# A change to a kernel

A Trainium2 kernel in raw Bass. Each change is traced through the code before it is run; then its result is given, and at the end why.

## The inputs

From the reference program:

~~~python
kernel_name = 'mk_macaron_d2_jaxref_r8_ec32c8'
~~~

The reference program's inputs, by name, type and shape:

~~~text
L0_attn_x: float32 [16, 256, 128]
L0_attn_Wq: float32 [128, 128]
L0_attn_Wk: float32 [128, 128]
L0_attn_Wv: float32 [128, 128]
L0_attn_Wbeta: float32 [16, 128]
L0_attn_bbeta: float32 [16]
L0_attn_Wmix: float32 [16, 128]
L0_attn_bmix: float32 [16]
L0_attn_Wgate: float32 [8, 128]
L0_attn_bgate: float32 [8]
L0_attn_Wout: float32 [128, 128]
L0_attn_bout: float32 [128]
L0_attn_ln_g: float32 [128]
L0_attn_ln_b: float32 [128]
L0_ffn_CB: float32 [128, 128]
L0_ffn_SCB: float32 [128]
L0_ffn_bias: float32 [128]
L1_attn_Wk: float32 [128, 128]
L1_attn_bk: float32 [128]
L1_attn_gk: float32 [128]
L1_attn_betak: float32 [128]
L1_attn_Wq: float32 [128, 128]
L1_attn_bq: float32 [128]
L1_attn_gq: float32 [128]
L1_attn_betaq: float32 [128]
L1_attn_Wv: float32 [128, 128]
L1_attn_bv: float32 [128]
L1_attn_gv: float32 [128]
L1_attn_betav: float32 [128]
L1_ffn_Wq: float32 [128, 128]
L1_ffn_bq: float32 [128]
L1_ffn_Wk: float32 [128, 128]
L1_ffn_bk: float32 [128]
L1_ffn_Wv: float32 [128, 128]
L1_ffn_bv: float32 [128]
L1_ffn_Wo: float32 [128, 128]
L1_ffn_bo: float32 [128]
L1_ffn_router_w: float32 [128, 1]
L1_ffn_router_b: float32 [1]
L1_ffn_W1: float32 [4, 128, 512]
L1_ffn_b1: float32 [4, 512]
L1_ffn_W2: float32 [4, 512, 128]
L1_ffn_b2: float32 [4, 128]
L1_ffn_ln1_g: float32 [128]
L1_ffn_ln1_b: float32 [128]
L1_ffn_ln2_g: float32 [128]
L1_ffn_ln2_b: float32 [128]
~~~

## The kernel

This version passes the check below. Parts that the changes do not touch are left out, as marked.

~~~python
from contextlib import ExitStack
import numpy as np
import concourse.bass as bass
from concourse import mybir
ALU = mybir.AluOpType
ACT = mybir.ActivationFunctionType
AX_X = mybir.AxisListType.X
F32 = mybir.dt.float32
BF16 = mybir.dt.bfloat16
I32 = mybir.dt.int32
P = 128
SEQS, T = 16, 256
TILES = SEQS * T // P
TP = 4
N = TP * P
PAIRS = TILES // TP
# ... lines 17 to 19 left out
FF, EXPERTS = 512, 4
# ... lines 21 to 24 left out
CK = 64
# ... lines 26 to 35 left out
BLOCKS = EXPERTS + OVER
# ... lines 37 to 43 left out
PACK = {}
# ... lines 45 to 57 left out
def uses(b, n, on, name=None):
    done = {"pre": 1, "main": 0, "post": -1}
    k, count = 0, None
    for item, stage in ORDER[b]:
        if isinstance(n, int):
            k += min(max(n + done[stage], 0), PAIRS)
        else:
            k += done[stage]
    for item, stage in ORDER[b]:
# ... lines 67 to 69 left out
        k += 1 if name and count is None and on[stage] else 0
    k = k if name is None else count
    return k if isinstance(n, int) else n * len(ORDER[b]) + k
def later(count):
    return not isinstance(count, int) or count > 0
# ... lines 75 to 85 left out
def program(nc, x, pack, rows, w1, w2, out):
    with ExitStack() as ctx:
# ... lines 88 to 94 left out
        X = sb("X", [P, TILES, P])
        W = sb("W", [P, PACKED])
# ... lines 97 to 102 left out
        st = sb("st", [P, TP, 6])
        mv = sb("mv", [P, TP, 2])
        ve = sb("ve", [P, TP])
        rs = sb("rs", [P, TP])
        minus = [sb(f"minus{i}", [P, TP]) for i in range(3)]
        off = [sb(f"off{i}", [P, TP]) for i in range(3)]
# ... lines 109 to 130 left out
        with ExitStack() as early:
            FY = [sb(f"FY{i}", [P, TP, P], scope=early) for i in range(2)]
# ... lines 133 to 219 left out
        WD = WK[:, :].rearrange("p (b r) -> p b r", b=OVER)
# ... lines 221 to 225 left out
        before = sb("before", [P, EXPERTS + 1])
# ... lines 227 to 251 left out
        dif12, mean12, var12 = (sb(f"{k}12", [P, 12]) for k in ("dif", "mean", "var"))
# ... lines 253 to 264 left out
        base = [(k + 1) // 2 * PAIRS for k in range(len(PHASES) + 1)]
        class F:
            link = sem("tokens_link")
            var = sem("tokens_var")
            rstd = sem("tokens_rstd")
            norm = sem("tokens_norm")
# ... lines 271 to 274 left out
        class L:
# ... lines 276 to 280 left out
            var = sem("lin_var")
            rstd = sem("lin_rstd")
            norm = sem("lin_norm")
# ... lines 284 to 309 left out
        class A:
# ... lines 311 to 317 left out
            var = sem("heads_var")
            rstd = sem("heads_rstd")
            norm = sem("heads_norm")
# ... lines 321 to 331 left out
            mid = sem("heads_mid")
# ... lines 333 to 362 left out
        class E:
# ... lines 364 to 383 left out
            acc = sem("exp_acc")
            var = sem("exp_var")
            rstd = sem("exp_rstd")
            norm = sem("exp_norm")
            g = sem("exp_g")
            b = sem("exp_b")
        class V:
            link_b = sem("attn_link_b")
            proj = sem("attn_proj")
            biased = sem("attn_biased")
            var12 = sem("attn_var12")
            rstd12 = sem("attn_rstd12")
            norm12 = sem("attn_norm12")
            g = sem("attn_g")
            kqv = sem("attn_kqv")
            kqT = sem("attn_kqT")
            kqc = sem("attn_kqc")
            s = sem("attn_s")
            nmx = sem("attn_nmx")
            e = sem("attn_e")
            pT = sem("attn_pT")
            pc = sem("attn_pc")
            av = sem("attn_av")
            yx = sem("attn_yx")
            sumr = sem("attn_sumr")
        TOLD = 2 * PAIRS
        schedule, runs, xp = [], {}, 1
        for name in PHASES:
# ... lines 412 to 418 stand in the diff
            dve.memset(tick[:, :], 0.0)
# ... lines 420 to 425 stand in the diff
                last = dve.tensor_scalar(dst(t), src(t), mv_[:, t, 0:1], rs_[:, t:t + 1], ALU.subtract, ALU.mult)
            return last
        LEADS = {"linear": {(PAIRS, i): i - 2 for i in range(PAIRS - 1)},
                 "experts": {(PAIRS + 2, 28): -2, (PAIRS + 3, 8): -1}}
        def nothing(n, i):
            pass
        def ahead(n):
            return (bank[6], bank[7], bank[6], bank[7]) if n >= 0 else (bank[0],) * 4
        def linear_steps(engine, step, between):
            step(-2, 0, True, False, False, False)
            step(-1, 1, True, True, False, False)
            step(0, 0, True, True, True, False)
            for n in range(1, PAIRS + 1):
                step(n, n % 2, n + 2 < PAIRS, n + 1 < PAIRS, n < PAIRS, True, between if n == PAIRS else nothing)
        def experts_steps(engine, step, between, start=-1):
            def stages(n):
                return [0 <= n - back < PAIRS for back in (-1, 0, 1, 2, 3, 4)]
            for n in range(start, PAIRS + 4):
                step(n, n % 2, *stages(n), between if n > PAIRS + 1 else nothing)
        def short_step(step, n):
            step(n, n % 2, n + 2 < PAIRS, 0 <= n + 1 < PAIRS, 0 <= n)
        def short_steps(engine, step, first, start_next):
            for n in range(first, 0):
                short_step(step, n)
            if first <= 0:
                with engine.Fori(0, PAIRS // 2 - 1) as it:
                    step(it * 2, 0, True, True, True)
                    step(it * 2 + 1, 1, True, True, True)
            for n in range(first if first > 0 else PAIRS - 2, PAIRS):
                if n == PAIRS - 1:
# ... lines 456 to 477 left out
        def _(sp):
# ... lines 479 to 481 left out
            for n in range(PAIRS):
                sp.dma_start(X[:, TP * n:TP * n + TP, :],
# ... lines 484 to 500 left out
            def experts(run, xp):
# ... lines 502 to 517 left out
                def step(n, par, pre, mx, att, post, exp, fin, between=nothing):
# ... lines 519 to 531 left out
                    if pre:
# ... lines 533 to 537 left out
                        for b in range(2):
                            h = slice(T * b, T * b + T)
                            for scr, pt, at, src in ((scr_q, PQ[0], 0, (0, 3)), (scr_q, PQ[0], 3, (0, 2)),
                                                     (scr_q, PQ[0], 5, (0, 1)), (scr_k, PQ[1], 0, (0, 0)),
                                                     (scr_k, PQ[1], 3, (1, 1)), (scr_k, PQ[1], 5, (2, 3))):
                                k = SLOTS - at if at == 5 else (3, 2)[at == 3]
                                if src[1] > src[0]:
                                    s = pt[:, src[0]:src[1], h]
                                else:
                                    s = over(pt[:, src[0]:src[0] + 1, h], [P, k, T])
                                sp.dma_start(scr[b, at:at + k].rearrange("s r t -> r s t"), s).then_inc(A.scr, 16)
# ... lines 549 to 561 left out
                        if att:
                            sp.wait_ge(A.s, n * 32 + 32 * g8)
                        load_parts(n + 1, 1, other)
                if run == 0:
                    sp.wait_ge(A.ones, 1)
                    for b in range(2):
                        for a in range(2):
                            r = 64 * a + SLOTS * D1
                            sp.dma_start(KS[b][r:r + 2, :, :, :].rearrange("p b g t -> p (b g t)"),
                                         ones[:, :]).then_inc(A.ready, 16)
                experts_steps(sp, step, nothing)
            for name, run, xp in schedule:
                if name == "experts":
                    experts(run, xp)
            with sp.Fori(0, PAIRS) as n:
                sp.wait_ge(x_of[-1], n + (base[-1] + 1))
                sp.dma_start(out[bass.ds(n * N, N), :].rearrange("(t p) c -> p t c", p=P),
                             X[:, bass.ds(n * TP, TP), :]).then_inc(stored, 16)
            sp.wait_ge(stored, 16 * PAIRS)
        @block.gpsimd
        def _(pool):
            def power(var_sem, rstd_sem, count, ve_, rs_):
                pool.wait_ge(var_sem, count)
                pool.tensor_tensor(rs_[:, :], ve_[:, :], half[:, 0:ve_.shape[1]], ALU.pow).then_inc(rstd_sem, 1)
            def power_off(var_sem, rstd_sem, count, ve_, rs_, k):
                power(var_sem, rstd_sem, count, ve_, rs_)
                pool.wait_ge(rstd_sem, count * 2 - 1)
                pool.tensor_tensor(off[k][:, :], minus[k][:, :], rs_[:, :], ALU.mult).then_inc(rstd_sem, 1)
# ... lines 590 to 596 stand in the diff
                        pool.tensor_tensor(XB[1 - par][:, :, :], X[:, bass.ds((n + 1) * TP, TP), :], row4("qbias"),
                                           ALU.add).then_inc(F.xb, 1)
                return step
            def linear(run, xp):
                def weigh_values(n, par, b):
                    vg = VG[par]
                    for dst, m, w, rows in ((VW1[:, b, 0, :], 2 * b, HJ * 2 * b, CK),
                                            (VW2[:, b, :], 2 * b, CK + HJ * b, P),
                                            (VW3[:, b, :], 2 * b, CK + HJ * 2 + HJ * b, P),
                                            (VW1[:, b, 1, :], 2 * b + 1, HJ * (2 * b + 1), CK)):
                        shape = [rows, J0, H0, E17]
                        weight = WE[0:rows, w:w + HJ].rearrange("p (h j) -> p j h", j=J0)
                        pool.tensor_tensor(dst[0:rows, :].rearrange("p (j h e) -> p j h e", j=J0, h=H0),
                                           over(vg[0:rows, m, :, 0:E17].unsqueeze(1), shape),
                                           over(weight.unsqueeze(3), shape), ALU.mult).then_inc(L.vw, 1)
                def step(n, par, stat, pre, main, post, between=nothing):
                    on = {"pre": pre, "main": main, "post": post}
                    if isinstance(n, int) and n == -1:
                        pool.wait_ge(rest_loaded, 16 * REST)
                    for i in range(8):
                        if main and i in (0, 1):
                            if i == 0:
                                pool.wait_ge(L.free[1], uses(1, n, on))
                                pool.wait_ge(L.vg, n + 1)
                                for b in (6, 7):
                                    if later(uses(b, n, on)):
                                        pool.wait_ge(L.full[b], uses(b, n, on))
                            weigh_values(n, par, i)
                        if main and i in (2, 3):
                            j = i - 2
                            pool.wait_ge(L.free[1], uses(1, n, on, f"cb{j}") + 1)
                            if post:
                                pool.wait_ge(L.full[7], uses(7, n, on, "t3") + 1)
                            pool.tensor_tensor(QP[:, j, :], qf[par][:, :], CB[:, j, :], ALU.mult).then_inc(L.qp, 1)
                        if main and i == 4:
                            pool.wait_ge(L.norm, n + 1)
                            if later(n - 1):
# ... lines 634 to 639 stand in the diff
                        if post and i == 6:
                            if later(n - 1):
                                pool.wait_ge(L.hn, n - 1)
                            power_off(L.var2, L.rstd2, n, ve2, rs2, 1)
                        if post and i == 7:
                            pool.wait_ge(L.hn, n)
                            pool.tensor_tensor(HG[:, :, :], HN[:, :, :], row4("lng"), ALU.mult).then_inc(L.hg, 1)
                            pool.wait_ge(L.hg, n)
                            pool.tensor_tensor(HG[:, :, :], HG[:, :, :], row4("lnb"), ALU.add).then_inc(L.xd, 1)
                            pool.wait_ge(L.xd, n)
                            at = bass.ds((n - 1) * TP, TP)
                            pool.tensor_tensor(X[:, at, :], X[:, at, :], HG[:, :, :], ALU.add).then_inc(x_of[xp], 1)
                        between(n, i)
                return step
            def experts(run, xp):
                g8 = 8 * run
# ... lines 656 to 661 stand in the diff
                        pool.wait_ge(E.pos, c - 2)
                        if later(c - 3):
                            pool.wait_ge(E.sorted, 16 * (c - 3))
                        if c == 3:
                            pool.wait_ge(E.packed, 16 * (4 * EXPERTS + 1))
                        for t in range(TP):
                            pool.indirect_dma_start(
                                out=scr_x, out_offset=bass.IndirectOffsetOnAxis(ap=POS[other][:, t:t + 1], axis=0),
                                in_=XS[other][:, t, :], in_offset=None).then_inc(E.scattered, 16)
                    if fin:
                        pool.wait_ge(E.ystored, 32 * (c - 3))
                        if later(c - 4):
                            pool.wait_ge(E.acc, c - 4)
                        for t in range(TP):
                            pool.indirect_dma_start(
                                out=YG[:, t, :], out_offset=None, in_=scr_y,
                                in_offset=bass.IndirectOffsetOnAxis(ap=POS[par][:, t:t + 1], axis=0)
                                ).then_inc(E.back, 16)
                    if mx:
                        pool.wait_ge(A.vev, c + 1)
                        if later(c * 32 - 32):
                            pool.wait_ge(A.pv, c * 32 - 32)
                        bv = over(row("bv").rearrange("p (o h d) -> p o h d", o=1, h=H1), [P, TP, H1, D1])
                        pool.tensor_tensor(V1[par][:, :, :, 0:D1],
                                           VS[:, :, :].rearrange("p t (h d) -> p t h d", h=H1), bv,
                                           ALU.add).then_inc(A.vcopied, 1)
                    between(n, 8)
                    if exp:
                        if later(c - 3):
                            pool.wait_ge(E.yused, 2 * (c - 3))
                        for k in range(OVER):
                            pool.indirect_dma_start(
                                out=WD[:, k, :], out_offset=None, in_=scr_w,
                                in_offset=bass.IndirectOffsetOnAxis(ap=WIX[other][:, k:k + 1], axis=0)
# ... lines 696 to 701 left out
                    if post:
                        power_off(A.var2, A.rstd2, c - 1, ve2, rs2, 1)
                    if pre:
                        for h in range(2):
                            pool.wait_ge(A.mid, c * 2 + (3 + h))
                            pool.tensor_tensor(PQ[h][:, 2, :], qkr[h][:, :], PQ[h][:, 1, :],
                                               ALU.subtract).then_inc(A.parts, 1)
                    if fin:
                        power_off(E.var, E.rstd, c - 3, ve3, rs3, 2)
# ... lines 711 to 717 left out
                    if fin:
                        pool.wait_ge(E.norm, c - 3)
# ... lines 720 to 723 left out
                    if mx:
                        pool.wait_ge(A.norm, c + 1)
# ... lines 726 to 728 left out
                if run == 0:
                    pool.wait_ge(x_of[xp - 2], base[xp - 2] + PAIRS)
# ... lines 731 to 739 left out
            def attn(run, xp):
# ... lines 741 to 743 left out
                def step(n, par, pre, mid, main):
                    other = 1 - par
                    if pre:
                        power(F.var, F.rstd, n + (TOLD + 3), ve, rs)
                    if mid:
                        pool.wait_ge(V.norm12, n + 2)
                        w = KQV[other][:, :, :, :].rearrange("p t k c -> p t (k c)")
                        pool.tensor_tensor(w, w, rows3("agk"), ALU.mult).then_inc(V.g, 1)
                        pool.wait_ge(V.g, n + 2)
                        pool.tensor_tensor(w, w, rows3("aek"), ALU.add).then_inc(V.kqv, 1)
                        pool.wait_ge(F.norm, n + (TOLD + 2))
                        pool.wait_ge(x_of[xp], n + base[xp])
                        pool.tensor_tensor(YX[other][:, :, :], YV[other][:, :, :], X[:, bass.ds((n + 1) * TP, TP), :],
                                           ALU.add).then_inc(V.yx, 1)
                    if pre:
                        pool.wait_ge(V.var12, n + 3)
                        pool.tensor_tensor(rs12[:, :], ve12[:, :], half12[:, :], ALU.pow).then_inc(V.rstd12, 1)
                return step
            pool.memset(half12[:, :], -0.5).then_inc(consts_done, 1)
            pool.memset(half[:, :], -0.5).then_inc(consts_done, 1)
            for b in range(2):
                pool.memset(VG[b][:, :, :, :], 0.0).then_inc(consts_done, 1)
            pool.memset(BT[:, :, :], 0.0).then_inc(consts_done, 1)
            pool.memset(STM[:, :, :], 0.0).then_inc(consts_done, 1)
            pool.wait_ge(consts_done, 6)
            pool.wait_ge(w_loaded, 32)
            pool.wait_ge(setup_done, 1)
            run_phases(pool, {"ffn": ffn, "linear": linear, "experts": experts, "attn": attn})
        @block.scalar
        def _(act):
# ... lines 774 to 779 stand in the diff
            def linear(run, xp):
                def grow(p, h):
                    act.wait_ge(L.d, p * 8 + (h + 1))
                    if later(p * 8 + (h - 1)):
                        act.wait_ge(L.a, p * 8 + (h - 1))
                    act.activation(DB[h % 2][:, :], bank[0][:, :], ACT.Exp).then_inc(L.de, 1)
                def step(n, par, stat, pre, main, post, between=nothing):
                    other = 1 - par
                    on = {"pre": pre, "main": main, "post": post}
                    def filled(b, name):
                        act.wait_ge(L.full[b], uses(b, n, on, name) + 1)
                    for i in range(8):
                        if pre and i == 0:
                            filled(1, "yt")
                            act.activation(YT0[:, :], bank[1][:, :], ACT.Copy).then_inc(L.free[1], 1)
                        if pre and i == 3:
                            act.wait_ge(L.sd, n + 2)
                            act.activation(LNB[:, :, :], SR[:, :, :], ACT.Ln).then_inc(L.ln, 1)
                        if main and i < 7:
                            grow(n, i + 1)
                        if (post and i == 0) or (main and i == 4):
                            hq = 1 if i == 0 else 0
                            act.wait_ge(L.av, n * 4 + i // 2)
                            if post and i == 4:
                                filled(7, "t3")
                            for c in range(2):
                                act.activation(OT0[hq][:, :, :, c, :],
                                               bank[4 + c][:, :].rearrange("p (m j t) -> p m j t", m=TP, j=J0),
# ... lines 808 to 827 left out
                        if pre and i == 4:
# ... lines 829 to 831 left out
                            for q in range(2):
                                act.activation(QX[other][:, q, :], qf[other][:, :], ACT.Copy,
                                               scale=hpar[:, q:q + 1]).then_inc(L.qx, 1)
# ... lines 835 to 842 left out
                        if pre and i == 6:
                            filled(1, "nst")
                            act.activation(NST[other][0:CK, :], bank[1][0:CK, :], ACT.Copy,
                                           scale=-1.0).then_inc(L.free[1], 1)
                            filled(1, "stk")
                            act.activation(STK[other][:, :], bank[1][:, 0:TP * CK], ACT.Copy).then_inc(L.free[1], 1)
                        if post and i == 7:
# ... lines 850 to 852 left out
                            for t in range(TP):
                                last = act.activation(HN[:, t, :], HR[:, t, :], ACT.Identity, scale=rs2[:, t:t + 1],
                                                      bias=off[1][:, t:t + 1])
                            last.then_inc(L.hn, 1)
                        if stat and i == 6:
                            act.wait_ge(L.rstd, n * 2 + 6)
                            if later(n + 1):
                                act.wait_ge(L.yr, n + 1)
                            for t in range(TP):
                                at = X[:, (n + 2) * TP + t, :]
                                last = act.activation(Y0[par][:, t, :], at, ACT.Identity, scale=rs[:, t:t + 1],
                                                      bias=off[0][:, t:t + 1])
                            last.then_inc(L.norm, 1)
# ... lines 866 to 869 left out
            def experts(run, xp):
                g8 = 8 * run
                def relu(p, b):
# ... lines 873 to 878 left out
                    for k in range(CH):
                        b0 = PACK["b1"][0] + CH * b + k
                        bias = W[:, b0:b0 + 1] if b < EXPERTS else WD[:, b - EXPERTS, B1_AT + k:B1_AT + k + 1]
                        last = act.activation(HB[b % 2][:, k, :], bank[6][:, k * P:(k + 1) * P], ACT.Relu, bias=bias)
                    last.then_inc(E.relu, 1)
                def step(n, par, pre, mx, att, post, exp, fin, between=nothing):
# ... lines 885 to 895 left out
                    for i in range(SLOTS_H):
# ... lines 897 to 903 left out
                        if pre and i in (4, 5):
                            act.wait_ge(A.rstd, 2 * c + 4)
                            if later(c):
                                act.wait_ge(A.yr, c)
                            for t in (2 * i - 8, 2 * i - 7):
                                at = X[:, (n + 1) * TP + t, :]
                                last = act.activation(Y1[other][:, t, :], at, ACT.Identity, scale=rs[:, t:t + 1],
                                                      bias=off[0][:, t:t + 1])
                            if i == 5:
                                last.then_inc(A.norm, 1)
# ... lines 914 to 918 left out
                        if pre and i == 9:
# ... lines 920 to 922 left out
                            act.activation(qk32[0][:, :], ahead(n)[1][:, :], ACT.Identity, bias=wt("bq")[:, 0:1],
                                           scale=float(D1) ** -0.5).then_inc(A.qev, 1)
                        if pre and i == 11:
# ... lines 926 to 928 left out
                            act.activation(qk32[1][:, :], ahead(n)[2][:, :], ACT.Identity,
                                           bias=wt("bk")[:, 0:1]).then_inc(A.kev, 1)
# ... lines 931 to 939 left out
                        if post and i in (18, 19):
# ... lines 941 to 943 left out
                            for t in (2 * i - 36, 2 * i - 35):
                                last = act.activation(ZN[:, t, :], Z[:, t, :], ACT.Identity, scale=rs2[:, t:t + 1],
                                                      bias=off[1][:, t:t + 1])
                            if i == 19:
                                last.then_inc(A.zn, 1)
                        if fin and i in (22, 23):
                            act.wait_ge(E.rstd, 2 * c - 6)
                            if later(c - 4):
                                act.wait_ge(E.g, c - 4)
                            for t in (2 * i - 44, 2 * i - 43):
                                last = act.activation(EN[:, t, :], AC[:, t, :], ACT.Identity, scale=rs3[:, t:t + 1],
                                                      bias=off[2][:, t:t + 1])
                            if i == 23:
                                last.then_inc(E.norm, 1)
                        if exp and i in (13, 15):
# ... lines 959 to 962 left out
                            at, to = (0, EXPERTS * P) if u == 0 else (EXPERTS * P, BLOCKS * P)
                            act.activation(XT[:, at:to], bank[6 + u][:, 0:to - at], ACT.Copy).then_inc(E.xt, 1)
# ... lines 965 to 970 left out
            def attn(run, xp):
                def step(n, par, pre, mid, main):
                    if pre:
                        act.wait_ge(F.turned, n + (TOLD + 3))
                        if later(n * 4 + 8):
                            act.wait_ge(V.proj, n * 4 + 8)
                        act.activation(YVT[:, :], bank[0][:, :], ACT.Copy).then_inc(F.copied, 1)
                    if main:
                        for t in range(TP):
                            act.wait_ge(V.nmx, n * 2 + (1 + t // 2))
                            act.activation(PA[:, t, :], bank[5 + t // 2][:, (t % 2) * T:(t % 2) * T + T], ACT.Exp,
                                           bias=nmx[:, t:t + 1], accum_out=esum[:, t:t + 1]).then_inc(V.e, 1)
# ... lines 983 to 985 left out
                    if mid:
# ... lines 987 to 996 left out
        def _(pe):
            ident = wt("ident")
            def ffn(run, xp):
                def step(n, par, pre, mid, main):
                    if main:
                        pe.wait_ge(F.copied, n + (8 * run + 1))
# ... lines 1003 to 1006 left out
                        last.then_inc(F.mm, 1)
                    if mid:
                        pe.wait_ge(F.norm, n + (8 * run + 2))
                        if later(n + (8 * run + 1)):
                            pe.wait_ge(F.copied, n + (8 * run + 1))
                        for t in range(TP):
                            last = pe.transpose(bank[1][:, t * P:(t + 1) * P], FY[1 - par][:, t, :], ident)
                        last.then_inc(F.turned, 1)
                return step
            def linear(run, xp):
# ... lines 1017 to 1057 left out
                def step(n, par, stat, pre, main, post, between=nothing):
# ... lines 1059 to 1063 left out
                    def turn(b, name, src):
                        room(b, name)
                        for t in range(TP):
                            last = pe.transpose(bank[b][:, t * P:(t + 1) * P], src(t), ident)
# ... lines 1068 to 1093 left out
                    def state(x):
# ... lines 1095 to 1099 left out
                        at = 2 * b * P
                        for hh in range(2):
# ... lines 1102 to 1105 left out
                            if k == 0:
                                last = pe.matmul(o, KTM[0:CK, at + CK * hh:at + CK * hh + CK], values(VW1[0:CK, b, 0, :]),
                                                 start=True, stop=True)
                            else:
                                last = pe.matmul(o, KTM[:, at + CK * hh:at + CK * hh + CK],
                                                 values((VW2, VW3)[k - 1][:, b, :]), start=True, stop=(k == 1))
                        if k == 2:
                            for hh in range(2):
                                at = (2 * b + 1) * P + CK * hh
                                o = bank[6 + x % 2][CK * hh:CK * hh + CK, 0:ST // 2].rearrange("p (j e) -> p j e", j=J0)
                                vw = VW1[0:CK, b, 1, :].rearrange("p (j q e) -> p j q e", j=J0, q=2)[:, :, hh, :]
                                last = pe.matmul(o, KTM[0:CK, at:at + CK], vw, start=False, stop=True)
# ... lines 1118 to 1171 left out
                    for i in range(8):
                        if pre and i == 0:
                            pe.wait_ge(L.norm, n + 2)
# ... lines 1175 to 1218 left out
            def experts(run, xp):
# ... lines 1220 to 1231 left out
                def down(p, b):
# ... lines 1233 to 1238 left out
                    for k in range(CH):
                        at = W2_AT + k * P
                        w = W2[:, b, k, :] if b < EXPERTS else WD[:, b - EXPERTS, at:at + P]
# ... lines 1242 to 1252 left out
                def weigh(q, par, seq, b, s0):
# ... lines 1254 to 1257 left out
                    at = s0 // 4 % 2 * T
                    for kt in range(2):
                        for r in range(PV_GROUP):
                            last = pe.matmul(bank[5][32 * r:32 * r + 32, at:at + T], V1[par][:, 2 * b + kt, s0 + r, :],
# ... lines 1262 to 1297 left out
                def turn(to, src, done):
                    for t in range(TP):
                        last = pe.transpose(to[:, t * P:(t + 1) * P], src[:, t, :], ident)
                    last.then_inc(done, 1)
                def project(to, src, weight, done):
                    for t in range(TP):
                        last = pe.matmul(to[:, t * P:(t + 1) * P], src[:, t * P:(t + 1) * P], weight,
                                         start=True, stop=True)
                    last.then_inc(done, 1)
                def step(n, par, pre, mx, att, post, exp, fin, between=nothing):
                    c = n + g8
                    other = 1 - par
                    def upto(lag):
                        return n + (1 - lag + g8) if not isinstance(n, int) else min(max(n - lag + 1, 0), PAIRS) + g8
                    if isinstance(n, int) and n == 0:
                        pe.wait_ge(x_of[xp - 1], base[xp - 1] + PAIRS)
# ... lines 1314 to 1316 left out
                    for i in range(SLOTS_H):
# ... lines 1318 to 1339 left out
                        if pre and i == 7:
                            pe.wait_ge(A.norm, c + 2)
# ... lines 1342 to 1423 left out
            def attn(run, xp):
                def step(n, par, pre, mid, main):
# ... lines 1426 to 1434 left out
                    if pre:
                        pe.wait_ge(F.norm, n + (TOLD + 3))
                        for t in range(TP):
                            last = pe.transpose(bank[0][:, t * P:(t + 1) * P], YV[par][:, t, :], ident)
                        last.then_inc(F.turned, 1)
                        pe.wait_ge(F.copied, n + (TOLD + 3))
# ... lines 1441 to 1446 left out
                    if main:
                        pe.wait_ge(V.e, n * 4 + 4)
                        for u in range(2):
                            for t in range(TP):
                                last = pe.transpose(bank[3 + u][:, t * P:(t + 1) * P], PA[:, t, u * P:(u + 1) * P],
                                                    ident)
                            last.then_inc(V.pT, 1)
                        pe.wait_ge(V.pc, n * 2 + 2)
                        if isinstance(n, int) and n == 0:
                            pe.wait_ge(E.yused, 2 * PAIRS)
                        pe.wait_ge(x_of[xp], n + base[xp])
                        for t in range(TP):
                            for u in range(2):
                                last = pe.matmul(bank[7][:, t * P:(t + 1) * P], PAT[u][:, t * P:(t + 1) * P],
                                                 KQV[par][:, 2 * (t // 2) + u, 2, :], start=(u == 0), stop=(u == 1))
                        last.then_inc(V.av, 1)
                    if mid:
                        pe.wait_ge(V.kqv, n + 2)
                        for h in range(2):
                            for t in range(TP):
                                last = pe.transpose(bank[3 + h][:, t * P:(t + 1) * P], KQV[other][:, t, h, :], ident)
                            last.then_inc(V.kqT, 1)
                return step
            pe.wait_ge(w_loaded, 32)
            pe.wait_ge(setup_done, 1)
            run_phases(pe, {"ffn": ffn, "linear": linear, "experts": experts, "attn": attn})
        @block.vector
        def _(dve):
            def xs(n):
# ... lines 1476 to 1490 stand in the diff
                        dve.wait_ge(F.xb, n + (8 * run + 1))
                        dve.tensor_tensor(X[:, bass.ds(n * TP, TP), :], tiles(2 + par), XB[par][:, :, :],
                                          ALU.add).then_inc(x_of[xp], 1)
                return step
            def linear(run, xp):
                def finish_tiles(link, n, b, other, on):
                    ps = [bank[6 + u][:, :].rearrange("p (h e) -> p h e", e=32) for u in range(2)]
                    for u in range(2):
                        dve.wait_ge(L.full[6 + u], uses(6 + u, n, on, f"t{2 * b + u}") + 1)
                        last = dve.tensor_scalar(den[:, u, :], ps[u][:, :, D0], DEN_EPS, None, ALU.add)
                    link(last)
                    link(dve.reciprocal(rec[:, :, :], den[:, :, :]))
                    link(dve.tensor_tensor(rw0[:, :, :], rec[:, :, :], WM[other][:, 2 * b:2 * b + 2, :], ALU.mult))
                    for u in range(2):
                        dve.tensor_tensor(PR[:, u, :, :], ps[u][:, :, 0:D0],
                                          over(rw0[:, u, :].unsqueeze(2), [P, HJ, D0]),
                                          ALU.mult).then_inc(L.free[6 + u], 1)
                    for u in range(2):
                        dve.wait_ge(L.free[6 + u], uses(6 + u, n, on, f"t{2 * b + u}") + 1)
                    pr = PR[:, :, :, :].rearrange("p u (q j r) e -> p u q j (r e)", q=2, j=J0)
                    dve.tensor_tensor(YO[:, 2 * b:2 * b + 2, :].rearrange("p u (q e) -> p u q e", q=2),
                                      pr[:, :, :, 0, :], pr[:, :, :, 1, :], ALU.add).then_inc(L.yo, 1)
                def weigh(n, i):
                    dve.wait_ge(L.de, n * 8 + (i + 1))
                    dve.wait_ge(L.s, n * 2 + (i // 4 + 1))
                    if later(n * 4 + (i // 2 - 1)):
                        dve.wait_ge(L.av, n * 4 + (i // 2 - 1))
                    s = bank[2 + i // 2 % 2][:, :].rearrange("p (m q t) -> p m q t", m=TP, q=2)[:, :, i % 2, :]
# ... lines 1519 to 1522 left out
                def step(n, par, stat, pre, main, post, between=nothing):
# ... lines 1524 to 1539 left out
                    for i in range(8):
# ... lines 1541 to 1598 left out
                        if stat and i == 4:
                            dve.wait_ge(x_of[xp - 1], n + (base[xp - 1] + 3))
                            for t in range(TP):
                                last = dve.bn_stats(st[:, t, :], xs(n + 2)(t))
# ... lines 1603 to 1612 left out
                        if stat and i == 5:
                            dve.memset(tick[:, :], 0.0)
                            for t in range(TP):
                                last = dve.bn_aggr(mv[:, t, :], st[:, t, :])
                            link_ln(last)
                            if later(n + 2):
                                dve.wait_ge(L.norm, n + 2)
                            dve.tensor_scalar(minus[0][:, :], mv[:, :, 0], -1.0, None, ALU.mult)
                            dve.tensor_scalar(ve[:, :], mv[:, :, 1], LN_EPS, None, ALU.add).then_inc(L.var, 1)
# ... lines 1622 to 1632 left out
                        if post and i == 6:
# ... lines 1634 to 1637 left out
                            dve.tensor_scalar(minus[1][:, :], mv2[:, :, 0], -1.0, None, ALU.mult)
# ... lines 1639 to 1655 left out
            def experts(run, xp):
# ... lines 1657 to 1681 left out
                def stats(src, st_, link):
                    for t in range(TP):
                        last = dve.bn_stats(st_[:, t, :], src(t))
                    link(last)
                def moments(st_, mv_, ve_, link, var_sem, k):
                    dve.memset(tick[:, :], 0.0)
                    for t in range(TP):
                        last = dve.bn_aggr(mv_[:, t, :], st_[:, t, :])
                    link(last)
                    dve.tensor_scalar(minus[k][:, :], mv_[:, :, 0], -1.0, None, ALU.mult)
                    dve.tensor_scalar(ve_[:, :], mv_[:, :, 1], LN_EPS, None, ALU.add).then_inc(var_sem, 1)
# ... lines 1693 to 1747 left out
                def step(n, par, pre, mx, att, post, exp, fin, between=nothing):
# ... lines 1749 to 1769 left out
                    for i in range(SLOTS_H):
# ... lines 1771 to 1778 left out
                        if pre and i == 0:
                            dve.wait_ge(x_of[xp - 1], n + (base[xp - 1] + 2))
                            stats(xs(n + 1), st, link_x)
                        if pre and i == 1:
                            if later(c + 1):
                                dve.wait_ge(A.norm, c + 1)
                            moments(st, mv, ve, link_x, A.var, 0)
# ... lines 1786 to 1794 left out
                        if fin and i == 16:
                            dve.wait_ge(E.back, 64 * (c - 3))
                            if later(c - 4):
                                dve.wait_ge(E.norm, c - 4)
# ... lines 1799 to 1813 left out
                        if pre and i in (13, 15):
                            h = (i - 13) // 2
                            dve.wait_ge(A.r1, c * 2 + (3 + h))
                            dve.tensor_copy(PQ[h][:, 1, :], qkr[h][:, :]).then_inc(A.mid, 1)
# ... lines 1818 to 1820 left out
                        if fin and i == 19:
                            moments(st3, mv3, ve3, link_e, E.var, 2)
# ... lines 1823 to 1832 left out
                        if fin and i == 29:
                            dve.wait_ge(E.b, c - 3)
                            at = bass.ds((n - 4) * TP, TP)
                            dve.tensor_tensor(X[:, at, :], X[:, at, :], EG[:, :, :], ALU.add).then_inc(x_of[xp], 1)
# ... lines 1837 to 1843 left out
                if run == 0:
                    dve.wait_ge(x_of[xp - 2], base[xp - 2] + PAIRS)
                    link = Link(dve, setup_link, 1, 4)
                    dve.memset(allone[:, :], 1.0)
                    link(dve.memset(run_sum, 1.0))
                    for e in range(EXPERTS):
                        dve.memset(expert_no[:, :, e], float(e))
                        dve.memset(own_at[:, :, e], float(P * e))
                        dve.memset(over_at[:, e:e + 1], float(P * (EXPERTS - 1 - e)))
                    for k in range(OVER):
                        dve.memset(filled[:, :, k], float(P * (k + 1)))
                        dve.memset(block_no[:, k, :], float(k))
                    dve.memset(before[:, 0:1], 0.0)
                    link(dve.memset(hot[:, TP, :], 0.0))
                    link(dve.tensor_tensor_scan(run_sum, run_sum, wt("ident"), 0.0, ALU.mult, ALU.add))
                    link(dve.tensor_tensor(below[:, :], run_sum, wt("ident"), ALU.subtract))
                    dve.tensor_reduce(part_no[:, :], run_sum, AX_X, ALU.add).then_inc(E.consts, 1)
                    dve.wait_ge(E.consts, 1)
                    dve.tensor_scalar(part_no[:, :], part_no[:, :], -1.0, float(P), ALU.mult,
                                      ALU.add).then_inc(E.consts, 1)
                    link.close()
                return step
            def attn(run, xp):
                def step(n, par, pre, mid, main):
                    other = 1 - par
                    if pre:
                        link = Link(dve, F.link, n + (TOLD + 2), 2)
                        dve.wait_ge(x_of[xp - 1], n + (base[xp - 1] + 3))
# ... lines 1872 to 1878 stand in the diff
                    if mid:
                        dve.wait_ge(V.rstd12, n + 2)
                        for u in range(12):
                            last = dve.tensor_scalar(KQV[other][:, u // 3, u % 3, :], RAW[:, u // 3, u % 3, :],
                                                     mean12[:, u:u + 1], rs12[:, u:u + 1], ALU.subtract, ALU.mult)
                        last.then_inc(V.norm12, 1)
                    if main:
                        for h in range(2):
                            dve.wait_ge(V.s, n * 2 + (1 + h))
                            dve.tensor_reduce(nmx[:, 2 * h:2 * h + 2],
                                              bank[5 + h][:, :].rearrange("p (u t) -> p u t", u=2), AX_X,
                                              ALU.max, negate=True).then_inc(V.nmx, 1)
                    if pre:
                        k = ROW["abk"]
                        if later(n + 2):
                            dve.wait_ge(V.norm12, n + 2)
                        for t in range(TP):
                            dve.wait_ge(V.proj, n * 4 + (t + 9))
                            dve.tensor_tensor(RAW[:, t, :, :].rearrange("p k c -> p (k c)"), bank[1 + t % 2][:, 0:3 * P],
                                              R[:, k:k + 3, :].rearrange("p k c -> p (k c)"),
                                              ALU.add).then_inc(V.biased, 1)
                        dve.wait_ge(V.biased, n * 4 + 12)
                        link = Link(dve, V.link_b, n + 2, 3)
                        for u in range(12):
                            last = dve.bn_stats(st12[:, u, :], RAW[:, u // 3, u % 3, :])
                        link(last)
                        dve.tensor_tensor(dif12[:, :], st12[:, :, 1], st12[:, :, 4], ALU.subtract)
                        dve.tensor_tensor(mean12[:, :], st12[:, :, 1], st12[:, :, 4], ALU.add)
# ... lines 1907 to 1913 left out
                    if main:
# ... lines 1915 to 1920 left out
                        for t in range(TP):
                            at = X[:, bass.ds(n * TP + t, 1), :].rearrange("p o c -> p (o c)")
                            last = dve.scalar_tensor_tensor(out=at, in0=bank[7][:, t * P:(t + 1) * P],
# ... lines 1924 to 1959 left out
            dve.tensor_copy(rs[:, :], wt("ident")[:, 0:TP]).then_inc(setup_done, 1)
            dve.wait_ge(x_loaded, 16 * PAIRS)
            dve.tensor_copy(rs2[:, :], wt("ident")[:, 0:TP]).then_inc(x_of[0], PAIRS)
            dve.tensor_copy(ve2[:, :], wt("ident")[:, 0:TP]).then_inc(x_of[1], PAIRS)
            run_phases(dve, {"ffn": ffn, "linear": linear, "experts": experts, "attn": attn})
def _lay_out(a):
# ... lines 1966 to 1968 left out
    def put(name, value):
        at, n = PACK[name]
        pack[:, at:at + n] = np.asarray(value).reshape(P, n)
# ... lines 1972 to 2017 left out
~~~

## The check

Each version is built for the chip and then run in the instruction-level simulator with its race detector on. The run must end, and the outputs must be finite and agree with the reference within bounds. A version can fail by a data race, a semaphore race, a deadlock, NaN or inf, wrong values, a read of memory that it has not written, or a refusal by the build. The simulator fills memory that was never written with NaN and refuses most reads of bytes that still belong to an earlier tile. The race detector takes semaphore waits and drains, with what follows from them, as order. Queue order serves between TensorE's matmuls and transposes, except in the row-tile case below; on another engine it does not order a compute instruction's write after an earlier compute instruction's read, whatever the distance. It also counts as data races, when nothing orders them, two engines on one PSUM bank and 32-partition quadrant, reads included; two matmuls from different row tiles of one tiling mode into one bank and quadrant; and two Pool instructions in which different Q7 cores both read or both write the same 16 partitions, the cores being counted from each operand's start partition. A wait on an engine's compute instruction covers its earlier compute instructions. Most reads of SBUF or PSUM bytes last written under another tensor's name are refused, padding included.

## Change 1, to the kernel above

~~~diff
--- before.py
+++ after.py
@@ -412,7 +412,7 @@
             schedule.append((name, runs.get(name, 0), xp))
             runs[name] = runs.get(name, 0) + 1
             xp += 1
-        def token_stats(dve, src, st_, mv_, ve_, link, var_sem):
+        def token_stats(dve, src, st_, mv_, ve_, link, var_sem, minus_=None):
             for t in range(TP):
                 last = dve.bn_stats(st_[:, t, :], src(t))
             link(last)
@@ -420,6 +420,8 @@
             for t in range(TP):
                 last = dve.bn_aggr(mv_[:, t, :], st_[:, t, :])
             link(last)
+            if minus_ is not None:
+                dve.tensor_scalar(minus_[:, :], mv_[:, :, 0], -1.0, None, ALU.mult)
             dve.tensor_scalar(ve_[:, :], mv_[:, :, 1], LN_EPS, None, ALU.add).then_inc(var_sem, 1)
         def token_norm(dve, src, dst, mv_, rs_):
             for t in range(TP):
@@ -590,7 +592,9 @@
             def ffn(run, xp):
                 def step(n, par, pre, mid, main):
                     if pre:
-                        power(F.var, F.rstd, n + (8 * run + 3), ve, rs)
+                        if later(n + (8 * run + 2)):
+                            pool.wait_ge(F.norm, n + (8 * run + 2))
+                        power_off(F.var, F.rstd, n + (8 * run + 3), ve, rs, 0)
                     if mid:
                         pool.wait_ge(x_of[xp - 1], n + (base[xp - 1] + 2))
                         pool.wait_ge(x_of[xp], n + base[xp])
@@ -634,6 +638,8 @@
                                 pool.wait_ge(L.free[7], uses(7, n, on, "t1" if post else "kt"))
                             pool.tensor_tensor(YR0[par][:, :, :], Y0[par][:, :, :], row4("bout"), ALU.add).then_inc(L.yr, 1)
                         if stat and i == 5:
+                            if n == -2:
+                                pool.wait_ge(F.norm, PAIRS)
                             if later(n + 2):
                                 pool.wait_ge(L.norm, n + 2)
                             power_off(L.var, L.rstd, n + 3, ve, rs, 0)
@@ -656,6 +662,8 @@
                 def step(n, par, pre, mx, att, post, exp, fin, between=nothing):
                     c = n + g8
                     if pre:
+                        if c == -1:
+                            pool.wait_ge(F.norm, 2 * PAIRS)
                         power_off(A.var, A.rstd, c + 2, ve, rs, 0)
                     other = 1 - par
                     if exp:
@@ -774,6 +782,12 @@
             def ffn(run, xp):
                 def step(n, par, pre, mid, main):
                     if mid:
+                        act.wait_ge(F.rstd, n * 2 + (16 * run + 4))
+                        for t in range(TP):
+                            at = X[:, bass.ds((n + 1) * TP + t, 1), :].rearrange("p o c -> p (o c)")
+                            last = act.activation(FY[1 - par][:, t, :], at, ACT.Identity, scale=rs[:, t:t + 1],
+                                                  bias=off[0][:, t:t + 1])
+                        last.then_inc(F.norm, 1)
                         act.wait_ge(F.turned, n + (8 * run + 2))
                         act.activation(FYT[1 - par][:, :], bank[1][:, :], ACT.Copy).then_inc(F.copied, 1)
                 return step
@@ -1476,15 +1490,12 @@
                 return lambda t: X[:, bass.ds(n * TP + t, 1), :].rearrange("p o c -> p (o c)")
             def ffn(run, xp):
                 def step(n, par, pre, mid, main):
-                    if mid:
-                        dve.wait_ge(F.rstd, n + (8 * run + 2))
-                        token_norm(dve, xs(n + 1), lambda t: FY[1 - par][:, t, :], mv, rs).then_inc(F.norm, 1)
                     if pre:
                         link = Link(dve, F.link, n + (8 * run + 2), 2)
                         dve.wait_ge(x_of[xp - 1], n + (base[xp - 1] + 3))
-                        if later(n + (8 * run + 2)):
-                            dve.wait_ge(F.norm, n + (8 * run + 2))
-                        token_stats(dve, xs(n + 2), st, mv, ve, link, F.var)
+                        if later(n * 2 + (16 * run + 4)):
+                            dve.wait_ge(F.rstd, n * 2 + (16 * run + 4))
+                        token_stats(dve, xs(n + 2), st, mv, ve, link, F.var, minus[0])
                         link.close()
                     if main:
                         dve.wait_ge(F.mm, n + (8 * run + 1))
@@ -1872,7 +1883,7 @@
                         token_stats(dve, xs(n + 2), st, mv, ve, link, F.var)
                         link.close()
                     if pre:
-                        dve.wait_ge(F.rstd, n + (TOLD + 3))
+                        dve.wait_ge(F.rstd, n + (2 * TOLD + 3))
                         if later(n + 1):
                             dve.wait_ge(V.yx, n + 1)
                         token_norm(dve, xs(n + 2), lambda t: YV[par][:, t, :], mv, rs).then_inc(F.norm, 1)
~~~

### Trace

1. Hunks in order.
 - `token_stats` gains `minus_`: one optional DVE `tensor_scalar` from `mv` into `minus_`, before the `ve` write.
 - Pool `ffn`: `power` becomes `power_off(F.var, F.rstd, …, 0)` with a wait on `F.norm`. `F.rstd` now rises by 2 per pair, and `off[0]` is written.
 - Pool `linear`: at `n == -2`, a wait for `F.norm >= PAIRS`.
 - Pool `experts`: at `c == -1`, a wait for `F.norm >= 2 * PAIRS`.
 - ACT `ffn`: four Identity activations from X to `FY[1 - par]`, reading `rs` and `off[0]`; they increment `F.norm`.
 - DVE `ffn`: the norm and its `F.rstd` wait go. The `F.norm` wait before the stats becomes an `F.rstd` wait, and `minus[0]` is passed.
 - DVE `attn`: the `F.rstd` constant becomes `2 * TOLD + 3`.

2. Constants. TILES = 16*256/128 = 32, so PAIRS = 8 and TOLD = 16. In the short phases, step n does `pre` for pair n+2, `mid` for pair n+1 and `main` for pair n.

3. `F.rstd` values.
 - Pool at run 0, n=-2 has count 1: the pow makes `F.rstd` 1, the wait `count * 2 - 1` = 1 is met, and the `off` write makes 2. A middle trip, n=2, has count 5 and leaves 10. The last, n=5, has count 8 and leaves 16. Run 1 ends at 32.
 - ACT waits for `n * 2 + (16 * run + 4)`: n=-1 gives 2 (pair 0), n=2 gives 8 (pair 3), n=6 gives 16 (pair 7); run 1 at n=6 gives 32. Each is the count after that pair's `off` write.
 - `attn` uses plain `power`, one increment per pair, so its first makes 33. The DVE wait at n=-2 is -2+32+3 = 33. `F.var` still rises by one per pair, so the pool's `n + (TOLD + 3)` = 17 stays right. The counts agree.

4. Are `minus[0]` and `mv` correct on DVE? The new instruction follows `link(last)`, which orders the `bn_aggr` write before it, as for the `ve` line. Input `mv_[:, :, 0]` and output are both [P, TP] fp32, the form `moments` already has. `F.var` is on the later `ve` instruction, and a wait on an engine's compute instruction covers its earlier compute instructions, so the pool sees `minus[0]`.

5. May DVE rewrite `ve`, `minus[0]`, `mv` and `st` in step n? It waits for `F.rstd >= n * 2 + 16 * run + 4`. At run 0, n=-1 that is 2: pair 0's pow and `off` are done, so both pool reads are past. The pool had itself waited for `F.var` 1, which covers the DVE reads of `mv`; the links cover `st`. At n=-2 of run 0 there is no earlier user.

6. Run 1, n=-2: the wait is 16, met by run 0 alone, though `linear` has since used `ve` and `minus[0]`. `LEADS` puts a short phase's step -2 in slot 0 of linear's step 8. The pool's last linear `power_off` on these is step 5, slot 5. After it the pool issues the value weights and `QP` of steps 6 and 7, and DVE's `weigh` in step 7 waits on `L.s` and `L.av`, from PE. The PE waits for `L.vw` and `L.qp` are in left-out lines. `ve` was rewritten at this place before the change too, with no wait on these pool reads in the removed lines, since `F.norm` 8 was equally old. The added exposure is only that `minus[0]` is read one instruction after `ve`, and the later pool instructions cover both.

7. Is the pool's rewrite of `rs` and `off[0]` ordered after the ACT reads? In step n it waits for `F.norm >= n + 8 * run + 2`. At n=-1 that is 1, pair 0 normalised; at n=5 it is 7, pair 6. ACT itself waited for the matching `F.rstd`, so the pool's own read of `rs` for `off` is covered as well. For run 1, n=-2 the wait of 8 is old, but linear's readers are covered: pool step 7 at slot 4 has `pool.wait_ge(L.norm, n + 1)`, which is 8. The boundary closes on that line.

8. The other boundaries. Linear step -2 writes `rs` after `F.norm >= 8`, all of run 0. Experts at c=-1 waits for 16. Is 16 reachable by then? `LEADS` for linear begins its successor at -2 with short steps, and `attn` needs both ffn runs before it through TOLD; linear is therefore followed by ffn run 1, and this agrees with experts' setup waiting for `x_of[xp - 2]`. PHASES itself is left out. The 16th increment is ACT's step 6 of run 1, ahead of the `n == PAIRS - 1` hand-over, so no cycle forms.

9. DVE at the hand-over from ffn lost its wait for the last `F.rstd`. Can linear's step -2 or experts' step -1 overwrite `ve` or `minus[0]` of pair 7 while the pool reads them? DVE's last ffn wait in run 1 is n=5, `F.rstd` 30, pair 6 only. However, main of n=6 waits for `F.xb` 6+9 = 15. That increment is from pool step 5's `mid`, which stands after step 5's `pre`, pair 7's `power_off`. Thus main 6 already covers both reads, even if the next phase begins before step 7. Run 0 has the same relation with 7. Closed by `dve.wait_ge(F.xb, n + (8 * run + 1))`.

10. ACT's new reads and writes.
 - X for pair n+1: `F.rstd` follows `F.var`, which follows DVE's wait on `x_of[xp - 1]`, so the data are there.
 - X of pair n is rewritten by DVE main n after `F.mm`, which follows `F.copied`, which ACT issues after its norm of that pair.
 - `FY[1 - par]` has two buffers. ACT in the previous step waited for `F.turned` of the previous pair, so the transpose that read this buffer two pairs ago is over. PE still waits for `F.norm` before it reads FY.
 - Operands: SBUF fp32 input and output [P, 128], scale and bias `[P, 1]`, as in linear's Identity calls. The Trainium skill's ScalarE page gives `func(scale * in + bias)`: x*rs + (-mean)*rs is the old result up to rounding.

11. `F.norm` now has ACT as producer for 1 to 16 and DVE for 17 on. Can two producers meet one wait? DVE's first attn increment follows main 7 of ffn run 1, which waits for `F.mm` 16, then `F.copied` 16, then ACT's 16th `F.norm`. The pool's wait for 16 is early in experts, and DVE's attn wait for `F.rstd` 33 follows the pool's later work. No mixture arises. `F.rstd` has the pool alone.

12. Cycles inside ffn. Pool step n `pre` needs ACT step n and DVE step n `pre`. ACT step n needs pool step n-1 and PE's transpose in step n, whose `F.norm` ACT gives first. PE main n needs ACT step n-1. DVE `pre` n needs pool step n-1, and main n needs PE main n and pool step n-1. Every edge goes back a step or to an earlier part of the step. Within linear's step 8, ACT's printed slot-7 work waits on pool slot 6, and on ACT pool slot 6's lead step waits only for slot 6. Some slot lines are left out; the printed ones form no cycle.

13. Weighing. No fault was found. The riskiest new access is DVE's overwrite of `ve` and `minus[0]` at the end of ffn, where the direct wait disappeared; `F.xb` 15 closes it. What remains is the linear-to-ffn lead, where some waits are unprinted. The forecast is that the version passes.

Verdict before the run: it passes the check (chance of passing: 86 in 100).

### Result

The version passed the check. It also gave the right result on a Trainium2 chip.

## Why change 1 passed

A near version failed with a data race:

~~~text
RaceCondition: Single-core race (core 0)
WRITE(rs) without proper synchronization with prior op READ(rs) which is Activation instruction #364, but this WRITE is only synchronized with Activation instructions through #363.
Prior Instruction I-3290 : ACT Activation wait:S[tokens_rstd]>=32 out=[dt.float32@FY1_set:[[512, 128], [1, 128]]] in=[dt.float32@X_set+3584:[[4096, 128], [1, 128]], dt.float32@off0_set:[[4, 128], [1, 1]], dt.float32@rs_set:[[4, 128], [1, 1]], 0] func=ActivationFunctionType.Identity 
[cut]
~~~

From that version to this one:

~~~diff
--- before.py
+++ after.py
@@ -639,4 +639,6 @@
                             pool.tensor_tensor(YR0[par][:, :, :], Y0[par][:, :, :], row4("bout"), ALU.add).then_inc(L.yr, 1)
                         if stat and i == 5:
+                            if n == -2:
+                                pool.wait_ge(F.norm, PAIRS)
                             if later(n + 2):
                                 pool.wait_ge(L.norm, n + 2)
@@ -661,4 +663,6 @@
                     c = n + g8
                     if pre:
+                        if c == -1:
+                            pool.wait_ge(F.norm, 2 * PAIRS)
                         power_off(A.var, A.rstd, c + 2, ve, rs, 0)
                     other = 1 - par
~~~

The move makes ACT, not DVE, the last reader of `rs` in ffn, and makes it a reader of `off[0]`. Both are rewritten by Pool's `power_off`. Inside ffn the wait on `F.norm` at `n + (8 * run + 2)` orders each rewrite, but pair 7's activations (ACT step 6) have no later `pre` of the same ffn run behind them. The next `power_off` on these buffers belongs to another phase.

The near version lacked exactly the two boundary waits. Its message names an ACT Identity activation, waiting `tokens_rstd` >= 32, reading `X_set+3584`, `off0_set` and `rs_set` into `FY1_set`. 32 is `n * 2 + (16 * run + 4)` at n=6, run 1, so this is the last pair of the second ffn run. A later WRITE(rs) is synchronized only through activation #363, one short of #364. The writer is cut from the message; by the code it is likely the experts `power_off` at `c == -1`. There `pool.wait_ge(F.norm, 2 * PAIRS)` waits for 16, which `last.then_inc(F.norm, 1)` raises after that pair's activations. The `n == -2` wait with `PAIRS` names the matching count after run 0, but there the reads are already ordered: DVE's main 7 waits for `F.mm` 8, which follows `F.copied` 8, before DVE raises the `L.var` that the pool's `power_off` waits for.

The rule, that queue order or old progress elsewhere does not order a write after another engine's read, comes from the check and the message.

The trace in hindsight. The forecast was right. Step 8 decided it: both boundary waits, 8 and 16, are the values that cover ACT's last activations. The final step ranks DVE's overwrite of `ve` and `minus[0]` as riskiest; the near run failed instead on `rs` at the boundary, which step 8 had closed.

Recounted: 16, 32 and 33 for `F.rstd`, and 15 for `F.xb`, hold. Steps 6 and 12 rested partly on left-out lines (the PE waits, some linear slots), and step 8 inferred the phase order because PHASES is left out. The pass settles these doubts for the simulator: no race at the linear-to-ffn lead and no deadlock. The chip run gave the right result.

To carry over. When a read of a shared buffer moves to another engine, check the last read of each phase against the first rewrite in the next phase, and require something that orders the two, such as a wait on that reader's own semaphore at its final count.
